# A change to a kernel

A Trainium2 kernel in raw Bass. Each change is traced through the code before it is run; then its result is given, and at the end why.

## The inputs

From the reference program:

~~~python
kernel_name = 'mk_gnn_preln_d4_gnn_r32_7301e0'
~~~

The reference program's inputs, by name, type and shape:

~~~text
x: float32 [3125, 128]
src: int32 [50000]
dst: int32 [50000]
edge_weight: float32 [50000]
L0_gnn_W: float32 [4, 128]
L0_gnn_a: float32 [4, 256]
L2_gnn_W1: float32 [8, 128, 64]
L2_gnn_a1: float32 [8, 128]
L2_gnn_W2: float32 [512, 128]
L2_gnn_a2: float32 [256]
L3_gnn_W1: float32 [128, 256]
L3_gnn_b1: float32 [256]
L3_gnn_g1: float32 [256]
L3_gnn_be1: float32 [256]
L3_gnn_W2: float32 [256, 256]
L3_gnn_b2: float32 [256]
L3_gnn_g2: float32 [256]
L3_gnn_be2: float32 [256]
L3_gnn_W3: float32 [256, 128]
L3_gnn_b3: float32 [128]
~~~

## The kernel

This version passes the check below. Parts that the changes do not touch are left out, as marked.

~~~python
from contextlib import ExitStack
import concourse.bass as bass
from concourse import mybir
F32 = mybir.dt.float32
F16 = mybir.dt.float16
BF16 = mybir.dt.bfloat16
I32 = mybir.dt.int32
ALU = mybir.AluOpType
ACT = mybir.ActivationFunctionType
AX = mybir.AxisListType
P = 128
N = 3125
D = 128
E = 50000
NB = -(-N // P)
# ... lines 16 to 24 left out
class Ctx:
    spent = []
    def __init__(self, nc, stack, stage):
        self.nc, self.stack, self.stage, self.sems = nc, stack, stage, []
# ... lines 29 to 31 left out
    def sb(self, name, shape, dt=F32):
        return self.stack.enter_context(self.nc.sbuf_tensor(f"{self.stage}_{name}", shape, dt))
# ... lines 34 to 36 left out
    def gather_sem(self, name):
        self.by_gather.append(self.sem(name))
# ... lines 39 to 41 left out
    def sem(self, name):
        self.sems.append(self.nc.alloc_semaphore(f"{self.stage}_{name}"))
        return self.sems[-1]
# ... lines 45 to 49 left out
    for sem in Ctx.spent:
        if sem in Ctx.by_gather:
# ... lines 52 to 54 left out
def prepare_edges(nc, src, dst, range_dram, K, h, gam, feat, sums, passed, rec_dram):
    with ExitStack() as stack:
# ... lines 57 to 73 left out
        v, rows_ready, turned, spread = c.sem("v"), c.sem("rows_ready"), c.sem("turned"), c.sem("spread")
        diag_ready, out_ready, stored, fetched = c.sem("diag_ready"), c.sem("out_ready"), c.sem("stored"), c.sem("fetched")
        kept, made = c.gather_sem("kept"), c.sem("made")
# ... lines 77 to 93 left out
        def _(pool):
# ... lines 95 to 101 left out
            for b in range(NB):
                pool.wait_ge(made, b // RECORD_GROUP + 1)
                pool.indirect_dma_start(rec_dram, bass.IndirectOffsetOnAxis(ap=K["order"][:, b:b + 1], axis=0),
                                        feat[:, b, 0, :], None).then_inc(kept, 16)
            pool.wait_ge(kept, 16 * NB)
        @block.vector
        def _(dve):
            done = [0]
            def step(ins):
                done[0] += 1
                ins.then_inc(v, 1)
                dve.wait_ge(v, done[0])
# ... lines 114 to 145 left out
            dve.wait_ge(spread, 1)
# ... lines 147 to 167 left out
        def _(pe):
# ... lines 169 to 178 left out
            last.then_inc(spread, 1)
# ... lines 180 to 189 left out
        self.eng, self.sem, self.n = eng, sem, 0
# ... lines 191 to 196 left out
        self.tile, self.sem, self.n = tile, sem, 0
# ... lines 198 to 203 left out
        self.eng, self.sem, self.n = eng, sem, 0
# ... lines 205 to 237 left out
def layer_norm(nc, K, h, stage, sums, passed, w, a_all, wa, w_dram, a_dram):
    with ExitStack() as stack:
        c = Ctx(nc, stack, stage)
        heads, _, F = w_dram.shape
        sq = c.sb("sq", [P, NB, D])
        product = c.sb("product", [P, heads, 2, F])
        mean, var, rstd = c.sb("mean", [P, NB]), c.sb("var", [P, NB]), c.sb("rstd", [P, NB])
# ... lines 245 to 249 left out
        def _(dve):
            step = Chain(dve, v)
            step(dve.tensor_reduce(mean[:, :], x[:, :, :], AX.X, ALU.add))
            step(dve.tensor_scalar(mean[:, :], mean[:, :], 1.0 / D, None, ALU.mult))
            step(dve.tensor_tensor(hd, x[:, :, :], mean[:, :].unsqueeze(2).to_broadcast([P, NB, D]), ALU.subtract))
            step(dve.tensor_tensor(sq[:, :, :], hd, hd, ALU.mult))
            step(dve.tensor_reduce(var[:, :], sq[:, :, :], AX.X, ALU.add))
            step(dve.tensor_scalar(var[:, :], var[:, :], 1.0 / D, 1e-5, ALU.mult, ALU.add))
# ... lines 258 to 272 left out
        def _(act):
# ... lines 274 to 276 left out
            act.activation(rstd[:, :], var[:, :], ACT.Sqrt).then_inc(a, 1)
HIGH_BITS = -4096
TANH_ONE = 7.99881172180175781
def halves(step, dve, a, high, low):
    step(dve.tensor_scalar(high.bitcast(I32), a.bitcast(I32), HIGH_BITS, None, ALU.bitwise_and))
    step(dve.tensor_tensor(low, a, high, ALU.subtract))
def product_error(step, dve, p, error, a2, b2, tmp):
    (ah, al), (bh, bl) = a2, b2
    step(dve.tensor_tensor(error, ah, bh, ALU.mult))
    step(dve.tensor_tensor(error, error, p, ALU.subtract))
# ... lines 287 to 289 left out
def add_product_once(step, dve, out, c, p, error, s, t, u):
    step(dve.tensor_tensor(s, p, c, ALU.add))
    step(dve.tensor_tensor(t, s, p, ALU.subtract))
    step(dve.tensor_tensor(u, s, t, ALU.subtract))
    step(dve.tensor_tensor(u, p, u, ALU.subtract))
    step(dve.tensor_tensor(t, c, t, ALU.subtract))
# ... lines 296 to 298 left out
class Division:
    GROUP = 5
    GROUPS = NB // GROUP
    def __init__(self, c, a, b, small, big):
        self.a, self.b = a, b
        self.inv, self.bh, self.bl = small
        self.q, self.qh, self.ql, self.m, self.high, self.low = big
# ... lines 306 to 309 left out
    def on_vector(self, step, dve):
# ... lines 311 to 313 left out
        def high_part(g):
# ... lines 315 to 317 left out
            for w in (bh, bl):
                step(dve.tensor_tensor(self.at(m, g), self.at(qh, g), wide(w, g), ALU.mult))
                step(dve.tensor_tensor(self.at(a, g), self.at(a, g), self.at(m, g), ALU.subtract))
        def low_part(g):
            for n, product in enumerate((self.high, self.low)):
                dve.wait_ge(self.lowered, 2 * g + n + 1)
                step(dve.tensor_tensor(self.at(a, g), self.at(a, g), self.at(product, g), ALU.subtract))
# ... lines 325 to 354 left out
def root_once(step, dve, root, v, cols):
    inv, rh, rl, e, m = (t[:, :] for t in cols)
    r, v = root[:, :], v[:, :]
    for last in (False, True):
# ... lines 359 to 362 left out
        step(dve.tensor_tensor(e, v, m, ALU.subtract))
        step(dve.scalar_tensor_tensor(m, rh, 2.0, rl, ALU.mult, ALU.mult))
        step(dve.tensor_tensor(e, e, m, ALU.subtract))
        step(dve.tensor_tensor(m, rl, rl, ALU.mult))
        step(dve.tensor_tensor(e, e, m, ALU.subtract))
        step(dve.scalar_tensor_tensor(m, e, 0.5, inv, ALU.mult, ALU.mult))
# ... lines 369 to 399 stand in the diff
        marks = []
        division = Division(c, h, root, cols[0:3], big)
        block = stack.enter_context(nc.Block())
# ... lines 403 to 415 stand in the diff
            step(dve.tensor_scalar(h, h, 0.0, None, ALU.max))
        if beside is not None:
            @block.gpsimd
            def _(pool):
# ... lines 420 to 426 stand in the diff
    heads = w_col.shape[1]
    LANES, RING, STRIPS = 8, 4, 7
    with ExitStack() as stack:
        c = Ctx(nc, stack, "once")
# ... lines 431 to 444 left out
        acc, s, t, u = (c.sb(n, [P, 2, NB, LANES])[:, :, :, :] for n in ("acc", "s", "t", "u"))
# ... lines 446 to 449 left out
        ones, spread, record_made, numbered, parted = (c.sem(n) for n in ("ones", "spread", "record_made", "numbered", "parted"))
# ... lines 451 to 460 left out
        def _(pool):
            put_records(pool, K, table, PUT_BEFORE, ET, listed)
# ... lines 463 to 472 left out
            wait_landed(pool, listed, ET)
            pool.wait_ge(stored, 16 * NB)
        @block.tensor
        def _(pe):
# ... lines 477 to 493 left out
            for k in range(heads):
                last = pe.transpose(s_bank[0:PARTS3, k * P:(k + 1) * P], split[:, k, :, :].rearrange("p a b -> p (a b)"), ident16[:, :])
            last.then_inc(spread, 1)
# ... lines 497 to 540 left out
        def _(dve):
            step = Chain(dve, v)
            def errors(k):
                dve.wait_ge(scaled, k + 1)
                for half in range(2):
                    at = slice(half * HALF, (half + 1) * HALF)
                    step(dve.tensor_scalar(part.bitcast(I32), hh[:, at].bitcast(I32), HIGH_BITS, None, ALU.bitwise_and))
                    for side in range(2):
# ... lines 549 to 553 left out
                        step(dve.scalar_tensor_tensor(es, part, ah[:, k, side:side + 1], p_rows[:, k % 2, side, at], ALU.mult, ALU.subtract))
                        step(dve.scalar_tensor_tensor(es, part, al[:, k, side:side + 1], es, ALU.mult, ALU.add))
                    step(dve.tensor_tensor(part, hh[:, at], part, ALU.subtract))
# ... lines 557 to 562 left out
            def sums(k):
                dve.wait_ge(taken, STRIPS * (4 * k + 5))
                step(dve.tensor_copy(acc, p[:, :, :, 0:LANES]))
                for i in range(1, D // LANES):
                    at = slice(i * LANES, (i + 1) * LANES)
                    add_product_once(step, dve, acc, acc, p[:, :, :, at], e[:, :, :, at], s, t, u)
                dve.sem_inc(added, 1)
                for w in (4, 2, 1):
                    two = acc[:, :, :, 0:2 * w].rearrange("p s b (l t) -> p s b l t", t=2)
# ... lines 572 to 574 left out
                    if w > 1:
                        step(dve.tensor_copy(acc[:, :, :, 0:w], s[:, :, :, 0:w]))
# ... lines 577 to 592 left out
            for k in range(3):
                step(dve.tensor_copy(split[:, :, k, :], own[:, :, :]))
                if k < 2:
                    step(dve.tensor_tensor(own[:, :, :], own[:, :, :], split[:, :, k, :], ALU.subtract))
            dve.sem_inc(parted, 1)
            dve.memset(y_flat, 0.0)
# ... lines 599 to 605 stand in the diff
LOAD_ROWS = SLOT_ROWS // 4
GROUP_E = 8
GROUPS_E = 49
ROUND_MAGIC = 12582912.0
TOP_DEGREE = 4000.0
# ... lines 611 to 613 left out
PARTS3 = 3 * NB
def read_edges(nc, src, dst, weight, low_dram, K):
    with ExitStack() as stack:
        c = Ctx(nc, stack, "lists")
        src_i, dst_i = c.sb("src_i", [P, 4, P], I32), c.sb("dst_i", [P, 4, P], I32)
# ... lines 619 to 623 left out
        saved, spread = c.sem("saved"), c.sem("spread")
# ... lines 625 to 634 left out
        def _(sp):
# ... lines 636 to 643 left out
            for k in range(4):
                at = slice(k * 98 * P, (k + 1) * 98 * P)
                sp.dma_start(K["low_wide"][:, at], broadcast(low_dram[at])).then_inc(spread, 16)
            sp.wait_ge(spread, 64)
# ... lines 648 to 671 left out
def count_before(nc, K):
# ... lines 673 to 675 left out
    with ExitStack() as stack:
        c = Ctx(nc, stack, "count")
        hot = c.sb("hot", [P, RING, GROUP_E, P], F16)
        iota_i = c.sb("iota_i", [P, P], I32)
        iota_h = c.sb("iota_h", [P, P], F16)
        iota_p_i = c.sb("iota_p_i", [P, 1], I32)
# ... lines 682 to 734 left out
def order_nodes(nc, K, row_dram):
    ON_DVE = 12
    with ExitStack() as stack:
        c = Ctx(nc, stack, "order")
        node, node_i = c.sb("node", [P, NB]), c.sb("node_i", [P, NB], I32)
# ... lines 740 to 744 left out
        iota_i, iota_b, iota_l = c.sb("iota_i", [P, P], I32), c.sb("iota_b", [P, NB]), c.sb("iota_l", [P, P])
# ... lines 746 to 761 left out
        turned, saved, spread, spread_heard = c.sem("turned"), c.sem("saved"), c.sem("spread"), c.sem("spread_heard")
        gathered, based = c.sem("gathered"), c.sem("based")
        degree = K["carry"][:, GROUPS_E, :]
        marks = {}
# ... lines 766 to 781 left out
        def split_count(step, dve, out_r, out_k, a):
            step(dve.tensor_scalar(out_k, a, 1.0 / 2048, ROUND_MAGIC, ALU.mult, ALU.add))
            step(dve.tensor_scalar(out_k, out_k, -ROUND_MAGIC, 2048.0, ALU.add, ALU.mult))
            step(dve.tensor_tensor(out_r, a, out_k, ALU.subtract))
        @block.vector
        def _(dve):
# ... lines 788 to 793 left out
            step(dve.tensor_tensor(key[:, :], key[:, :], node[:, :], ALU.subtract))
            step(dve.tensor_scalar(low_key[:, :], key[:, :], -1.0, None, ALU.mult))
            marks["key"] = step.n
# ... lines 797 to 803 left out
            marks["turned"] = step.n
            dve.wait_ge(spread, 16)
# ... lines 806 to 820 left out
            marks["hot"] = step.n
            dve.wait_ge(gathered, 1)
            step(dve.tensor_copy(deg_s[:, :], p_valued[:, 2 * NB:3 * NB]))
            step(dve.tensor_tensor(deg_s[:, :], deg_s[:, :], p_valued[:, 3 * NB:4 * NB], ALU.add))
            marks["deg_s"] = step.n
# ... lines 826 to 833 left out
            marks["most"] = step.n
            dve.wait_ge(based, 1)
            step(dve.tensor_copy(base_row[:, :], p_base[:, 0:NB + 1]))
            step(dve.tensor_copy(K["ends"][:, :], p_ends[0:PARTS3, 0:2]))
# ... lines 838 to 841 left out
            step(dve.tensor_copy(K["passes"][:, :], total[:, :]))
# ... lines 843 to 848 left out
            step(dve.tensor_tensor(K["before"][:, :, 0:GROUP_E, :], K["before"][:, :, 0:GROUP_E, :],
                                   full.unsqueeze(2).to_broadcast([P, GROUPS_E, GROUP_E, NB]), ALU.add))
        @block.tensor
        def _(pe):
            pe.wait_ge(v, marks["key"])
            pe.transpose(p_turn[0:NB, 0:P], key[:, :], K["ident"][:, :]).then_inc(turned, 1)
            pe.wait_ge(v, marks["hot"])
# ... lines 856 to 858 left out
            last.then_inc(gathered, 1)
            pe.wait_ge(v, marks["deg_s"])
            pe.transpose(p_turn[0:NB, P:2 * P], deg_s[:, :], K["ident"][:, :]).then_inc(turned, 1)
            pe.wait_ge(shaped, 3)
            pe.wait_ge(v, marks["most"])
            clear(pe, K, p_base, NB + 1)
            clear(pe, K, p_ends, 2)
            for k in range(2):
                add_product(pe, p_base[:, 0:NB + 1], most_wide[:, k, :], below[:, :])
                add_product(pe, p_ends[0:PARTS3, 0:1], below3[:, :, :].rearrange("p a c -> p (a c)"), most_two[:, k:k + 1])
                last = add_product(pe, p_ends[0:PARTS3, 1:2], upto3[:, :, :].rearrange("p a c -> p (a c)"), most_two[:, k:k + 1])
            last.then_inc(based, 1)
        @block.sync
        def _(sp):
            sp.wait_ge(v, marks["turned"])
            sp.dma_start(row_dram.rearrange("(b p) -> b p", p=P), turned_sb[:, :]).then_inc(saved, 16)
            sp.wait_ge(saved, 16)
            sp.dma_start(key_row[:, :], broadcast(row_dram)).then_inc(spread, 16)
            sp.wait_ge(spread, 16)
# ... lines 878 to 884 left out
def wait_landed(eng, landed, count):
    for k in range(IN_FLIGHT):
        eng.wait_ge(landed[k], 16 * ((count - k + IN_FLIGHT - 1) // IN_FLIGHT))
def put_records(pool, K, table, first, end, listed):
    for t in range(first, end):
        lanes = min(P, E - t * P)
        pool.indirect_dma_start(table, bass.IndirectOffsetOnAxis(ap=K["place"][0:lanes, t:t + 1], axis=0),
                                K["record"][0:lanes, t, :], None).then_inc(listed[t % IN_FLIGHT], 16)
        K["spacing"].keep(pool)
def blank_table(nc, K, table):
    n_passes = nc.values_load(K["passes"][0:1, 0:1], min_val=1, max_val=MOST_PASSES)
    with nc.Fori(0, n_passes) as turn:
        with ExitStack() as stack:
            blanked = Ctx(nc, stack, "blank").sem("blanked")
            with nc.Block() as block:
                @block.sync
                def _(sp):
                    blank = K["zero"].bitcast(I32)[0:LOAD_ROWS, 0:2 * P]
                    sp.dma_start(slot_rows(table, turn), blank.unsqueeze(1).to_broadcast([LOAD_ROWS, 4, 2 * P])).then_inc(blanked, 16)
                    sp.wait_ge(blanked, 16)
# ... lines 905 to 910 stand in the diff
        ident16 = c.sb("ident16", [P, P], F16)
# ... lines 912 to 917 stand in the diff
        zeroed, gathered = c.sem("zeroed"), c.lanes("gathered")
        x = K["x"]
        block = stack.enter_context(nc.Block())
        tiles = GROUPS_E * GROUP_E
        def low_of(t):
            return K["low_wide"][:, t * P:(t + 1) * P]
        @block.gpsimd
        def _(pool):
# ... lines 926 to 931 left out
            for b in range(NB):
                pool.indirect_dma_start(x[:, b, :], None, x_dram, bass.IndirectOffsetOnAxis(ap=K["order"][:, b:b + 1], axis=0),
                                        bounds_check=N - 1, oob_is_err=False).then_inc(gathered[b % IN_FLIGHT], 16)
                K["spacing"].keep(pool)
            wait_landed(pool, gathered, NB)
        @block.vector
# ... lines 938 to 944 stand in the diff
                step(dve.tensor_tensor(picked[:, g % 2, :, :, :], view, hot, ALU.mult))
                dve.sem_inc(taken, 1)
# ... lines 947 to 952 stand in the diff
                if q >= EQUAL:
                    pe.wait_ge(masked, q - EQUAL + 1)
                bank = p_equal[q % EQUAL]
                pe.matmul(bank[:, :], ident16[:, :], earlier[:, :, :].rearrange("p a b -> p (a b)"), start=True, stop=True)
# ... lines 957 to 1017 left out
def ball_points(nc, K, feat, h, gam):
    with ExitStack() as stack:
        c = Ctx(nc, stack, "ball")
        big = [c.sb(f"big{k}", [P, NB, D])[:, :, :] for k in range(6)]
        acc = c.sb("acc", [P, NB, 16])
        norm, th, s2 = c.sb("norm", [P, NB]), c.sb("th", [P, NB]), c.sb("s2", [P, NB])
        cols = [c.sb(f"col{k}", [P, NB]) for k in range(5)]
        v, a = c.sem("v"), c.sem("a")
        marks = []
        division = Division(c, h[:, :, :], norm, cols[0:3], big)
        block = stack.enter_context(nc.Block())
        def wide(t):
            return t[:, :].unsqueeze(2).to_broadcast([P, NB, D])
        @block.vector
# ... lines 1032 to 1038 stand in the diff
            step(dve.tensor_scalar(norm[:, :], norm[:, :], 1e-15, None, ALU.max))
            step(dve.tensor_scalar(cols[0][:, :], norm[:, :], 20.0, None, ALU.min))
            marks.append(step.n)
            dve.wait_ge(a, 3)
            near, e, m = cols[0][:, :], cols[1][:, :], cols[2][:, :]
            step(dve.tensor_scalar(e, e, 1.0, None, ALU.add))
            step(dve.reciprocal(e, e))
            step(dve.tensor_scalar(e, e, -2.0, 1.0, ALU.mult, ALU.add))
            step(dve.tensor_tensor(e, e, th[:, :], ALU.subtract))
            step(dve.scalar_tensor_tensor(m, near, 1.0, e, ALU.is_ge, ALU.mult))
            step(dve.tensor_tensor(th[:, :], th[:, :], m, ALU.add))
            step(dve.scalar_tensor_tensor(th[:, :], norm[:, :], TANH_ONE, th[:, :], ALU.is_ge, ALU.max))
# ... lines 1051 to 1057 stand in the diff
            step(dve.tensor_scalar(gam[:, :], gam[:, :], 2.0, None, ALU.mult))
            step(dve.tensor_scalar(feat[:, :, 0, D], gam[:, :], -1.0, None, ALU.add))
        @block.scalar
        def _(act):
            act.wait_ge(v, marks[0])
            act.activation(norm[:, :], s2[:, :], ACT.Sqrt).then_inc(a, 1)
            act.wait_ge(v, marks[1])
            act.activation(th[:, :], norm[:, :], ACT.Tanh).then_inc(a, 1)
            act.activation(cols[1][:, :], cols[0][:, :], ACT.Exp, scale=2.0).then_inc(a, 1)
            division.on_scalar(act)
def blend_and_count(nc, c, table, rec_dram, ct_dram, K, passed, sums, turn):
    PART, PARTS_KEPT, LAG = 8, 13, 3
# ... lines 1070 to 1075 left out
    raw, row_f = c.sb("raw", [LOAD_ROWS, 4, 2 * P], I32), c.sb("row_f", [LOAD_ROWS, 2, 4, P])
    live, weight = c.sb("live", [P, SLOT_ROWS]), c.sb("weight", [P, SLOT_ROWS])
    here, ends = c.sb("here", [PARTS3, SLOT_ROWS], BF16), c.sb("ends", [PARTS3, SLOT_ROWS])
    slot, when_i = c.sb("slot", [P, SLOT_ROWS], I32), c.sb("when_i", [P, SLOT_ROWS], I32)
    when, chunk_row = c.sb("when", [P, SLOT_ROWS]), c.sb("chunk_row", [1, SLOT_ROWS], I32)
# ... lines 1081 to 1085 left out
    gathered = [c.gather_sem(f"gathered{k}") for k in range(PARTS_KEPT)]
# ... lines 1087 to 1100 left out
    with nc.Block() as block:
        @block.gpsimd
        def _(pool):
            pool.iota(when_i[:, :], [[1, SLOT_ROWS]], base=0, channel_multiplier=0).then_inc(counting, 1)
            pool.wait_ge(ready, 1)
            for t in range(SLOT_ROWS):
# ... lines 1107 to 1109 left out
                pool.indirect_dma_start(got[:, t % KEPT, :], None, rec_dram,
                                        bass.IndirectOffsetOnAxis(ap=slot[:, t:t + 1], axis=0)).then_inc(gathered[part % PARTS_KEPT], 16)
# ... lines 1112 to 1114 left out
        def _(dve):
# ... lines 1116 to 1118 left out
            step(dve.tensor_scalar(ends[:, :], when[0:PARTS3, :], K["ends"][:, 1:2], None, ALU.is_lt))
            step(dve.scalar_tensor_tensor(here[:, :], when[0:PARTS3, :], K["ends"][:, 0:1], ends[:, :], ALU.is_ge, ALU.mult))
# ... lines 1121 to 1135 left out
            def add_row(t):
                part = t // PART
                if t % PART == 0:
                    dve.wait_ge(gathered[part % PARTS_KEPT], 16 * PART * (part // PARTS_KEPT + 1))
# ... lines 1140 to 1179 left out
        def _(pe):
# ... lines 1181 to 1184 left out
            pe.matmul(p_reach[:, 0:SLOT_ROWS], K["reach_rows"][:, :], here[:, :], start=True, stop=True)
# ... lines 1186 to 1211 left out
        def _(sp):
            sp.dma_start(raw[:, :, :], slot_rows(table, turn)).then_inc(loaded, 16)
# ... lines 1214 to 1218 left out
def add_midpoints(nc, K, sums):
    top = 1.0 - 1e-7
    with ExitStack() as stack:
# ... lines 1222 to 1230 left out
        def _(dve):
            step = Chain(dve, v)
            den, sign, n2, norm, u, w, t, inv, lg = (cols[n][:, :] for n in cols)
# ... lines 1234 to 1274 left out
        def _(act):
            n2, norm, u, t, lg = (cols[n][:, :] for n in ("n2", "norm", "u", "t", "lg"))
# ... lines 1277 to 1397 left out
def sum_neighbours(nc, c, table, rec_dram, K, s_rows, passed, y, turn):
    PART, HELD = 8, 8
# ... lines 1400 to 1424 left out
    gathered = [c.gather_sem(f"gathered{k}") for k in range(HELD)]
    when, here = got[:, HELD * PART - 1, 0:SLOT_ROWS], got[0:PARTS3, HELD * PART - 2, :].bitcast(BF16)[:, 0:SLOT_ROWS]
    when_i, counting = slot, c.sem("counting")
    def wait_gathered(eng, part):
        eng.wait_ge(gathered[part % HELD], (part // HELD + 1) * 16 * PART)
    def rows_of(part):
        return slice(part % HELD * PART, (part % HELD + 1) * PART)
    with nc.Block() as block:
        @block.sync
        def _(sp):
            sp.dma_start(raw[:, :, :], slot_rows(table, turn)).then_inc(loaded, 16)
        @block.gpsimd
        def _(pool):
            pool.iota(when_i[:, :], [[1, SLOT_ROWS]], base=0, channel_multiplier=0).then_inc(counting, 1)
            pool.wait_ge(ready, 1)
            for part in range(first_part[SETS]):
                if part == HELD - 1:
                    pool.wait_ge(turned, 3)
                for t in range(part * PART, (part + 1) * PART):
                    if t >= HELD * PART:
                        pool.wait_ge(added, t - HELD * PART + 1)
                    pool.indirect_dma_start(got[:, t % (HELD * PART), :], None, rec_dram,
                                            bass.IndirectOffsetOnAxis(ap=slot[:, t:t + 1], axis=0)).then_inc(gathered[part % HELD], 16)
# ... lines 1448 to 1451 left out
        def _(pe):
# ... lines 1453 to 1457 left out
            pe.matmul(p_reach[:, 0:SLOT_ROWS], K["reach_rows"][:, :], here, start=True, stop=True).then_inc(turned, 1)
# ... lines 1459 to 1537 left out
def finish_once(nc, K, y):
    heads = 4
    with ExitStack() as stack:
# ... lines 1541 to 1556 left out
        def _(dve):
# ... lines 1558 to 1563 left out
            def subtract_high(k):
                for part in (bh, bl):
                    step(dve.tensor_tensor(m, qh, wide(part, k), ALU.mult))
                    step(dve.tensor_tensor(head(k), head(k), m, ALU.subtract))
            def subtract_low(k):
                for n, product in enumerate((low_high, low_low)):
                    dve.wait_ge(products, 2 * k + n + 1)
                    step(dve.tensor_tensor(head(k), head(k), product, ALU.subtract))
# ... lines 1572 to 1659 left out
def first_layer(nc, K, table, listed, rec_dram, w_dram, a_dram):
    heads = w_dram.shape[0]
    with ExitStack() as stack:
        c = Ctx(nc, stack, "first")
        passed = c.sb("passed", [P, 1])
        s_rows = c.sb("s_rows", [PARTS3, heads, P], BF16)
        y = c.sb("y", [P, NB, heads, D + 1])
        with ExitStack() as inner:
            ci = Ctx(nc, inner, "scored")
# ... lines 1669 to 1675 stand in the diff
                def _(sp):
                    sp.dma_start(w_all[:, :, 0:D], broadcast(w_dram)).then_inc(kept, 16)
                    sp.dma_start(w_col[:, :], w_dram.rearrange("h f -> f h"), allow_slow_non_contiguous=True).then_inc(kept, 16)
                    sp.dma_start(a_col[:, :, :], a_dram.rearrange("h (t f) -> f h t", t=2), allow_slow_non_contiguous=True).then_inc(kept, 16)
                    sp.wait_ge(kept, 48)
            scores_once(nc, K, h, w_all, w_col, a_col, s_col, d_col, s_rows, y, passed, table, listed, rec_dram)
        end_layer(nc)
        n_passes = nc.values_load(K["passes"][0:1, 0:1], min_val=1, max_val=MOST_PASSES)
        with nc.Fori(0, n_passes) as turn:
            with ExitStack() as s:
                sum_neighbours(nc, Ctx(nc, s, "sum"), table, rec_dram, K, s_rows, passed, y, turn)
            end_pass(nc)
        finish_once(nc, K, y)
def sort_edges(nc, K, stack, src, dst, weight, low_dram, row_dram, x_dram, table, listed):
    tiles = GROUPS_E * GROUP_E
    kept = Ctx(nc, stack, "edges")
    K.update(record=kept.sb("record", [P, 4 * P, 2], I32), place=kept.sb("place", [P, tiles], I32),
             order=kept.sb("order", [P, NB], I32), reach=kept.sb("reach", [P, NB]), ends=kept.sb("ends", [PARTS3, 2]),
             passes=kept.sb("passes", [1, 1], I32), reach_rows=kept.sb("reach_rows", [PARTS3, P], BF16),
             number=kept.sb("number", [PARTS3, 1], BF16))
    with ExitStack() as inner:
        ci = Ctx(nc, inner, "sort")
        K.update(hi=ci.sb("hi", [P, 4 * P], F16), low=ci.sb("low", [P, 4 * P], F16), low_wide=ci.sb("low_wide", [P, tiles * P], F16),
                 block=ci.sb("block", [P, tiles, NB], F16), iota_p=ci.sb("iota_p", [P, 1]),
                 carry=ci.sb("carry", [P, GROUPS_E + 1, NB]), before=ci.sb("before", [P, GROUPS_E, GROUP_E + 1, NB], F16),
                 home=ci.sb("home", [P, GROUPS_E, 2, NB], F16))
# ... lines 1702 to 1705 left out
        blank_table(nc, K, table)
        place_edges(nc, K, x_dram)
    spread_parts(nc, K, "reach", K["reach"][:, :].unsqueeze(1), K["reach_rows"][:, :].unsqueeze(1))
    number_chunks(nc, K)
def project_heads(nc, K, h, w, wa, rows, s_col, s_rows, rec_dram, h_dram):
    _, heads, F = w.shape
    WIDTH = heads * (F + 1)
    with ExitStack() as stack:
# ... lines 1714 to 1722 left out
        parted, spread = c.sem("parted"), c.sem("spread")
        v, ones, kept, stored = c.sem("v"), c.sem("ones"), c.sem("kept"), c.gather_sem("stored")
        block = stack.enter_context(nc.Block())
        @block.sync
        def _(sp):
            sp.dma_start(h_dram.rearrange("(b p) f -> p b f", p=P), h[:, :, :]).then_inc(kept, 16)
            sp.wait_ge(kept, 16)
# ... lines 1730 to 1741 left out
        def _(pe):
# ... lines 1743 to 1758 left out
            for k in range(heads):
                last = pe.transpose(spread_bank[0:PARTS3, k * P:(k + 1) * P], split[:, k, :, :].rearrange("p a b -> p (a b)"), ident16[:, :])
            last.then_inc(spread, 1)
# ... lines 1762 to 1775 left out
        def _(dve):
# ... lines 1777 to 1784 left out
            for k in range(3):
                step(dve.tensor_copy(split[:, :, k, :], own[:, :, :]))
                if k < 2:
                    step(dve.tensor_tensor(own[:, :, :], own[:, :, :], split[:, :, k, :], ALU.subtract))
            dve.sem_inc(parted, 1)
            dve.wait_ge(spread, 1)
            step(dve.tensor_copy(s_rows[:, :, :], spread_bank[0:PARTS3, 0:heads * P].rearrange("q (k l) -> q k l", l=P)))
def attend_rows(nc, c, table, rec_dram, ct_dram, cs_dram, K, s_rows, passed, own, y, turn):
    heads, F1 = y.shape[2], y.shape[3]
    WIDTH = heads * F1
    BUFS, ROWS = 3, 13
# ... lines 1796 to 1799 left out
    live, slot = c.sb("live", [P, SLOT_ROWS]), c.sb("slot", [P, SLOT_ROWS], I32)
    here, ends = c.sb("here", [PARTS3, SLOT_ROWS], BF16), live[0:PARTS3, :]
    when, when_i = c.sb("when", [P, SLOT_ROWS]), slot
    chunk_wide, chunk_ids = c.sb("chunk_wide", [1, SLOT_ROWS]), c.sb("chunk_ids", [1, SLOT_ROWS // IDS], I32)
    got = c.sb("got", [P, BUFS, ROWS, WIDTH + heads])
    spare = got[0:LOAD_ROWS, BUFS - 1, :, :].rearrange("p r f -> p (r f)")
    raw = spare.bitcast(I32)[:, 0:8 * P].rearrange("p (q x) -> p q x", q=4)
# ... lines 1807 to 1819 left out
    spread, kept, leaked, exped, factors = (c.sem(n) for n in ("spread", "kept", "leaked", "exped", "factors"))
    scaled, weighed, added = c.sem("scaled"), c.sem("weighed"), c.sem("added")
    gathered = [c.gather_sem(f"gathered{k}") for k in range(BUFS)]
    with nc.Block() as block:
        @block.sync
        def _(sp):
            sp.dma_start(raw[:, :, :], slot_rows(table, turn)).then_inc(loaded, 16)
# ... lines 1827 to 1841 left out
        def _(pool):
            pool.iota(when_i[:, :], [[1, SLOT_ROWS]], base=0, channel_multiplier=0).then_inc(counting, 1)
            pool.wait_ge(ready, 1)
            for n in range(SETS):
                buf = n % BUFS
                for r in range(ROWS):
# ... lines 1848 to 1850 left out
                    pool.indirect_dma_start(got[:, buf, r, :], None, rec_dram,
                                            bass.IndirectOffsetOnAxis(ap=slot[:, t:t + 1], axis=0)).then_inc(gathered[buf], 16)
        @block.tensor
        def _(pe):
# ... lines 1855 to 1857 left out
            pe.matmul(p_reach[:, 0:SLOT_ROWS], K["reach_rows"][:, :], here[:, :], start=True, stop=True).then_inc(turned, 1)
            pe.matmul(p_chunk[0:1, 0:SLOT_ROWS], K["number"][:, :], here[:, :], start=True, stop=True).then_inc(turned, 1)
            for h in range(heads):
                if h >= 4:
                    pe.wait_ge(kept, h - 3)
                pe.matmul(p_own[h % 4][:, 0:SLOT_ROWS], s_rows[:, h, :], here[:, :], start=True, stop=True).then_inc(spread, 1)
# ... lines 1864 to 1871 left out
            pe.wait_ge(kept, heads)
# ... lines 1873 to 1889 left out
        def _(dve):
# ... lines 1891 to 1908 left out
            dve.wait_ge(kept, heads)
            regs = [dve.alloc_register(f"row_of{k}") for k in range(ID_REGS)]
            one_id = dve.alloc_register("one_id")
            def leak(n):
                buf, at = n % BUFS, slice(n * ROWS, (n + 1) * ROWS)
                dve.wait_ge(gathered[buf], (n // BUFS + 1) * 16 * ROWS)
# ... lines 1915 to 1956 left out
            step(dve.tensor_copy(K["out_deg"][:, :], degrees[:, 0:NB]))
# ... lines 1958 to 1960 left out
        def _(act):
            act.preload_act_table(ACT.Exp)
            for h in range(heads):
                act.wait_ge(spread, h + 1)
                act.copy(own[:, h, :], p_own[h % 4][:, 0:SLOT_ROWS]).then_inc(kept, 1)
# ... lines 1966 to 2096 left out
def attend_last(nc, K, h_dram, back_dram, row3_dram, ct_dram):
# ... lines 2098 to 2100 left out
    with ExitStack() as stack:
# ... lines 2102 to 2107 left out
        acc = [[c.ps(f"acc{s}{b}") for b in range(3)] for s in range(2)]
# ... lines 2109 to 2111 left out
        v, spread, by_act, by_dve, factors = (c.sem(n) for n in ("v", "spread", "by_act", "by_dve", "factors"))
# ... lines 2113 to 2141 left out
        def _(pe):
            pe.wait_ge(returned, 16)
            for m, at, w in strips():
# ... lines 2145 to 2149 left out
                last.then_inc(spread, 1)
# ... lines 2151 to 2166 left out
        def _(act):
# ... lines 2168 to 2172 left out
            for m, at, w in strips():
                if m % 2 == 0:
                    act.wait_ge(spread, m + 1)
# ... lines 2176 to 2200 left out
        def _(dve):
            step = Chain(dve, v)
            step(dve.tensor_scalar(none[:, :], K["out_deg"][:, :], 0.5, None, ALU.is_lt))
            dve.wait_ge(returned, 16)
            step(dve.tensor_scalar(bias[:, :], d_col, -1.0, None, ALU.mult))
            for m, at, w in strips():
                if m % 2 == 1:
                    dve.wait_ge(spread, m + 1)
# ... lines 2209 to 2211 left out
            def mean(i):
# ... lines 2213 to 2249 left out
    heads, _, F = w1_dram.shape
# ... lines 2251 to 2292 left out
def fourth_layer(nc, K, ct_dram, cs_dram, row_dram, p_dram, out_dram):
    RING = 10
    TAIL = N - (NB - 1) * P
    with ExitStack() as stack:
# ... lines 2297 to 2305 left out
        mean, var, root = c.sb("mean", [P, NB]), c.sb("var", [P, NB]), c.sb("root", [P, NB])
# ... lines 2307 to 2311 left out
        stats, moments = c.sb("stats", [P, 4, 7, 6]), c.sb("moments", [P, 4, 2])
# ... lines 2313 to 2321 left out
        v, rooted, weights, saved, spread = (c.sem(n) for n in ("v", "rooted", "weights", "saved", "spread"))
# ... lines 2323 to 2339 left out
        def _(sp):
# ... lines 2341 to 2354 left out
            sp.dma_start(inv_row[:, :], broadcast(row_dram)).then_inc(spread, 16)
# ... lines 2356 to 2475 left out
        def _(act):
# ... lines 2477 to 2492 left out
            def take_root(k):
                act.wait_ge(measured, k + 1)
                act.activation(rstd[:, k:k + 1], moments[:, k, 1:2], ACT.Sqrt).then_inc(rooted, 1)
            for g in range(STRIPS):
                at, n = strip_blocks(g)
                act.wait_ge(squared, g + 1)
                act.activation(root[:, at:at + n], var[:, at:at + n], ACT.Sqrt).then_inc(rooted, 1)
# ... lines 2500 to 2531 left out
        def _(dve):
# ... lines 2533 to 2535 left out
            def low_part(s, g):
# ... lines 2537 to 2539 left out
                step(dve.tensor_tensor(z2[s % 2][:, at:at + count, 1, :], whole[:, n % 2, 0:count * P].rearrange("p (b f) -> p b f", f=P),
                                       z2[s % 2][:, at:at + count, 0, :], ALU.subtract))
                dve.sem_inc(split, 1)
            def take_turns(turns):
                for i, (s, g) in enumerate(turns):
# ... lines 2545 to 2550 left out
                    else:
                        step(dve.tensor_tensor(out.rearrange("p (b f) -> p b f", f=P), turn_bank[:, 0:count * P].rearrange("p (b f) -> p b f", f=P),
                                               wide_of(K["inv_in"][:, at:at + count], count), ALU.mult))
# ... lines 2554 to 2567 left out
            def measure(use, rows, k):
# ... lines 2569 to 2571 left out
                step(dve.bn_aggr(moments[:, k, :], stats[:, k, :, :].rearrange("p a b -> p (a b)")))
                step(dve.tensor_scalar(moments[:, k, 1:2], moments[:, k, 1:2], 1e-5, None, ALU.add))
# ... lines 2574 to 2577 left out
            def normalise(o):
                measure(f"hidden{o}", two[o], o)
                invert_root(o)
                for m, at, w in strips():
                    step(dve.tensor_scalar(two[o][:, at:at + w], two[o][:, at:at + w], moments[:, o, 0:1], rstd[:, o:o + 1], ALU.subtract, ALU.mult))
# ... lines 2583 to 2586 left out
            inverse_degree(step, dve, inv, K["out_deg"])
# ... lines 2588 to 2591 left out
            for g in range(STRIPS):
                at, n = strip_blocks(g)
                xg, hg, sg = x[:, at:at + n, :], h[:, 0:n, :], sq[:, 0:n, :]
                step(dve.tensor_reduce(mean[:, at:at + n], xg, AX.X, ALU.add))
                step(dve.tensor_scalar(mean[:, at:at + n], mean[:, at:at + n], 1.0 / D, None, ALU.mult))
                step(dve.tensor_tensor(hg, xg, wide_of(mean[:, at:at + n], n), ALU.subtract))
                step(dve.tensor_tensor(sg, hg, hg, ALU.mult))
                step(dve.tensor_reduce(var[:, at:at + n], sg, AX.X, ALU.add))
                step(dve.tensor_scalar(var[:, at:at + n], var[:, at:at + n], 1.0 / D, 1e-5, ALU.mult, ALU.add))
                dve.sem_inc(squared, 1)
                dve.wait_ge(rooted, g + 1)
                step(dve.reciprocal(root[:, at:at + n], root[:, at:at + n]))
                step(dve.tensor_tensor(hg, hg, wide_of(root[:, at:at + n], n), ALU.mult))
                step(dve.tensor_scalar(hg, hg, 0.0, None, ALU.max))
                step(dve.tensor_scalar(z2[0][:, at:at + n, 0, :], hg, SPLIT, None, ALU.mult))
                step(dve.scalar_tensor_tensor(z2[0][:, at:at + n, 1, :], hg, SPLIT, z2[0][:, at:at + n, 0, :], ALU.mult, ALU.subtract))
# ... lines 2608 to 2610 left out
            dve.wait_ge(spread, 16)
# ... lines 2612 to 2636 left out
            for o in range(2):
                invert_root(2 + o)
                step(dve.tensor_tensor(gain[:, o:o + 1], rstd[:, 2 + o:3 + o], g2[:, o:o + 1], ALU.mult))
                step(dve.tensor_tensor(offset[:, o:o + 1], moments[:, 2 + o, 0:1], gain[:, o:o + 1], ALU.mult))
                step(dve.tensor_tensor(offset[:, o:o + 1], be2[:, o:o + 1], offset[:, o:o + 1], ALU.subtract))
# ... lines 2642 to 2673 left out
def gnn_kernel(nc, x, src, dst, edge_weight, l0_w, l0_a, l2_w1, l2_a1, l2_w2, l2_a2, w1, b1, g1, be1, w2, b2, g2, be2, w3, b3, out):
    def scratch(name, size, dt):
        return nc.dram_tensor(name, [size], dt).ap()
    ct, cs = scratch("ct", NP * NP, F16), scratch("cs", NP * NP, F16)
    inv_row = scratch("inv_row", NP, F32)
    ranges = scratch("ranges", 512, I32)
    rec = nc.dram_tensor("rec", [NP, RECORD], F32).ap()
    rec1 = nc.dram_tensor("rec1", [NP, D + 1], F32).ap()
    table = nc.dram_tensor("table", [MOST_PASSES * SLOTS, 2], I32).ap()
    h2 = nc.dram_tensor("h2", [NP, D], F32).ap()
    back = nc.dram_tensor("back", [NP, 2 * D], F32).ap()
    row3 = nc.dram_tensor("row3", [NP, D + 3], F32).ap()
    rec2 = nc.dram_tensor("rec2", [NP, 8 * (D // 2 + 1) + 8], F32).ap()
    low, key = scratch("low", 4 * P * P, F16), scratch("key", NP, F32)
    with ExitStack() as stack:
# ... lines 2689 to 2694 stand in the diff
            listed = kept.lanes("listed")
            K["spacing"] = Spacing(kept.sb("pause", [P, 4])[:, :], kept.sem("paused"))
            sort_edges(nc, K, inner, src, dst, edge_weight, low, key, x, table, listed)
            end_layer(nc)
            first_layer(nc, K, table, listed, rec, l0_w, l0_a)
            second_layer(nc, K, src, dst, ranges, table, rec1, ct)
            end_layer(nc)
            third_layer(nc, K, table, rec2, h2, back, row3, ct, cs, l2_w1, l2_a1, l2_w2, l2_a2)
# ... lines 2703 to 2708 left out
def kernel(**inputs):
# ... lines 2710 to 2714 left out
    for name in _INS:
# ... lines 2716 to 2719 left out
        args.append(nc.dram_tensor(f"in_{name}_dram", a.shape, mybir.dt.from_np(a.dtype), kind="ExternalInput").ap())
    args.append(nc.dram_tensor("out_0_dram", (N, D), F32, kind="ExternalOutput").ap())
# ... lines 2722 to 2724 left out
~~~

## The check

Each version is built for the chip and then run in the instruction-level simulator with its race detector on. The run must end, and the outputs must be finite and agree with the reference within bounds. A version can fail by a data race, a semaphore race, a deadlock, NaN or inf, wrong values, a read of memory that it has not written, or a refusal by the build. The simulator fills memory that was never written with NaN and refuses most reads of bytes that still belong to an earlier tile. The race detector takes semaphore waits and drains, with what follows from them, as order. Queue order serves between TensorE's matmuls and transposes, except in the row-tile case below; on another engine it does not order a compute instruction's write after an earlier compute instruction's read, whatever the distance. It also counts as data races, when nothing orders them, two engines on one PSUM bank and 32-partition quadrant, reads included; two matmuls from different row tiles of one tiling mode into one bank and quadrant; and two Pool instructions in which different Q7 cores both read or both write the same 16 partitions, the cores being counted from each operand's start partition. A wait on an engine's compute instruction covers its earlier compute instructions. Most reads of SBUF or PSUM bytes last written under another tensor's name are refused, padding included.

## Change 1, to the kernel above

~~~diff
--- before.py
+++ after.py
@@ -369,31 +369,53 @@
         step(dve.tensor_tensor(r, r, m, ALU.add))
 def sum_by_lanes(step, dve, a, acc, out):
     step(dve.tensor_tensor(acc[:, :, :], a[:, :, 0:16], a[:, :, 16:32], ALU.add))
+    yield
     for k in range(2, 8):
         step(dve.tensor_tensor(acc[:, :, :], acc[:, :, :], a[:, :, 16 * k:16 * k + 16], ALU.add))
+        yield
     for w in (8, 4):
         four = acc[:, :, 0:2 * w].rearrange("p b (u t l) -> p b u t l", t=2, l=4)
         for u in range(w // 4):
             step(dve.tensor_tensor(acc[:, :, 4 * u:4 * u + 4], four[:, :, u, 0, :], four[:, :, u, 1, :], ALU.add))
+            yield
     step(dve.tensor_tensor(acc[:, :, 0:1], acc[:, :, 0:1], acc[:, :, 1:2], ALU.add))
+    yield
     step(dve.tensor_tensor(acc[:, :, 2:3], acc[:, :, 2:3], acc[:, :, 3:4], ALU.add))
+    yield
     step(dve.tensor_tensor(out[:, :].unsqueeze(2), acc[:, :, 0:1], acc[:, :, 2:3], ALU.add))
+    yield
 def sum_by_windows(step, dve, a, acc, out):
     win = a.rearrange("p b (w s) -> p b w s", s=32)
     four = acc[:, :, 0:4]
     step(dve.tensor_tensor(four, win[:, :, :, 0], win[:, :, :, 1], ALU.add))
+    yield
     for s in range(2, 32):
         step(dve.tensor_tensor(four, four, win[:, :, :, s], ALU.add))
+        yield
     o = out[:, :].unsqueeze(2)
     step(dve.tensor_tensor(o, acc[:, :, 0:1], acc[:, :, 1:2], ALU.add))
+    yield
     for w in (2, 3):
         step(dve.tensor_tensor(o, o, acc[:, :, w:w + 1], ALU.add))
-def layer_norm_once(nc, K, h, stage, beside=None):
+        yield
+def centre_and_square(step, dve, x, mean, var, h, squares, acc):
+    for _ in sum_by_lanes(step, dve, x, acc, mean):
+        yield
+    step(dve.tensor_scalar(mean[:, :], mean[:, :], 1.0 / D, None, ALU.mult))
+    step(dve.tensor_tensor(h, x, mean[:, :].unsqueeze(2).to_broadcast([P, NB, D]), ALU.subtract))
+    yield
+    step(dve.tensor_tensor(squares, h, h, ALU.mult))
+    yield
+    for _ in sum_by_windows(step, dve, squares, acc, var):
+        yield
+    step(dve.tensor_scalar(var[:, :], var[:, :], 1.0 / D, 1e-5, ALU.mult, ALU.add))
+def layer_norm_once(nc, K, h, stage, beside=None, moments=None):
     with ExitStack() as stack:
         c = Ctx(nc, stack, stage)
         big = [c.sb(f"big{k}", [P, NB, D])[:, :, :] for k in range(6)]
         acc = c.sb("acc", [P, NB, 16])
-        mean, var, root = c.sb("mean", [P, NB]), c.sb("var", [P, NB]), c.sb("root", [P, NB])
+        mean, var = moments or (c.sb("mean", [P, NB]), c.sb("var", [P, NB]))
+        root = c.sb("root", [P, NB])
         cols = [c.sb(f"col{k}", [P, NB]) for k in range(5)]
         v, a = c.sem("v"), c.sem("a")
         x = K["x"]
@@ -403,13 +425,12 @@
         @block.vector
         def _(dve):
             step = Chain(dve, v)
-            sum_by_lanes(step, dve, x[:, :, :], acc, mean)
-            step(dve.tensor_scalar(mean[:, :], mean[:, :], 1.0 / D, None, ALU.mult))
-            step(dve.tensor_tensor(h, x[:, :, :], mean[:, :].unsqueeze(2).to_broadcast([P, NB, D]), ALU.subtract))
-            step(dve.tensor_tensor(big[0], h, h, ALU.mult))
-            sum_by_windows(step, dve, big[0], acc, var)
-            step(dve.tensor_scalar(var[:, :], var[:, :], 1.0 / D, 1e-5, ALU.mult, ALU.add))
-            marks.append(step.n)
+            if moments is None:
+                for _ in centre_and_square(step, dve, x[:, :, :], mean, var, h, big[0], acc):
+                    pass
+                marks.append(step.n)
+            else:
+                step(dve.tensor_tensor(h, x[:, :, :], mean[:, :].unsqueeze(2).to_broadcast([P, NB, D]), ALU.subtract))
             dve.wait_ge(a, 1)
             root_once(step, dve, root, var, cols)
             division.on_vector(step, dve)
@@ -420,7 +441,8 @@
                 beside(pool)
         @block.scalar
         def _(act):
-            act.wait_ge(v, marks[0])
+            if moments is None:
+                act.wait_ge(v, marks[0])
             act.activation(root[:, :], var[:, :], ACT.Sqrt).then_inc(a, 1)
             division.on_scalar(act)
 def scores_once(nc, K, h, w_all, w_col, a_col, s_col, d_col, s_rows, y, passed, table, listed, rec_dram):
@@ -599,7 +621,7 @@
             dve.wait_ge(spread, 1)
             step(dve.tensor_copy(s_rows[:, :, :], s_bank[0:PARTS3, 0:heads * P].rearrange("q (k l) -> q k l", l=P)))
 IN_FLIGHT = 4
-PUT_BEFORE = 66
+PUT_BEFORE = 50
 SLOT_ROWS = 416
 SLOTS = SLOT_ROWS * P
 MOST_PASSES = -(-(E + ET) // SLOT_ROWS)
@@ -905,6 +927,7 @@
         end_pass(nc)
 def place_edges(nc, K, x_dram):
     EQUAL, FOUND = 3, 3
+    FIRST_NORM, NORM_STEPS = 23, 2
     with ExitStack() as stack:
         c = Ctx(nc, stack, "place")
         earlier = c.sb("earlier", [P, 4, P], F16)
@@ -912,6 +935,7 @@
         same = c.sb("same", [P, EQUAL, 4, P], F16)
         picked = c.sb("picked", [P, 2, GROUP_E, 2, NB])
         place = c.sb("place", [P, 2, GROUP_E, 2])
+        centred, squares, acc = c.sb("centred", [P, NB, D]), c.sb("squares", [P, NB, D]), c.sb("acc", [P, NB, 16])
         p_equal = [c.ps(f"p_equal{k}") for k in range(EQUAL)]
         p_found = [c.ps(f"p_found{k}") for k in range(FOUND)]
         begun, v, equal, masked, found, taken = (c.sem(n) for n in ("begun", "v", "equal", "masked", "found", "taken"))
@@ -938,7 +962,14 @@
         def _(dve):
             step = Chain(dve, v)
             step(dve.tensor_copy(ident16[:, :], K["ident"][:, :]))
+            mean, var = K["moments"]
+            norm = centre_and_square(step, dve, x[:, :, :], mean, var, centred[:, :, :], squares[:, :, :], acc)
             for g in range(GROUPS_E):
+                if g == FIRST_NORM:
+                    wait_landed(dve, gathered, NB)
+                if g >= FIRST_NORM:
+                    for _ in range(NORM_STEPS):
+                        next(norm, None)
                 dve.wait_ge(found, g + 1)
                 hot = K["block"][:, g * GROUP_E:(g + 1) * GROUP_E, :].unsqueeze(2).to_broadcast([P, GROUP_E, 2, NB])
                 view = p_found[g % FOUND][:, 0:GROUP_E * 2 * NB].rearrange("p (t a b) -> p t a b", a=2, b=NB)
@@ -947,6 +978,8 @@
                 step(dve.tensor_reduce(place[:, g % 2, :, :], picked[:, g % 2, :, :, :], AX.X, ALU.add))
                 step(dve.scalar_tensor_tensor(K["place"][:, g * GROUP_E:(g + 1) * GROUP_E], place[:, g % 2, :, 0], float(P),
                                               place[:, g % 2, :, 1], ALU.mult, ALU.add))
+            for _ in norm:
+                pass
         @block.tensor
         def _(pe):
             def compare(q):
@@ -1032,7 +1065,8 @@
         def _(dve):
             step = Chain(dve, v)
             step(dve.tensor_tensor(big[0], h[:, :, :], h[:, :, :], ALU.mult))
-            sum_by_windows(step, dve, big[0], acc, s2)
+            for _ in sum_by_windows(step, dve, big[0], acc, s2):
+                pass
             marks.append(step.n)
             dve.wait_ge(a, 1)
             root_once(step, dve, norm, s2, cols)
@@ -1051,7 +1085,8 @@
             step(dve.tensor_tensor(h[:, :, :], h[:, :, :], wide(th), ALU.mult))
             division.on_vector(step, dve)
             step(dve.tensor_tensor(big[0], h[:, :, :], h[:, :, :], ALU.mult))
-            sum_by_lanes(step, dve, big[0], acc, s2)
+            for _ in sum_by_lanes(step, dve, big[0], acc, s2):
+                pass
             step(dve.tensor_scalar(s2[:, :], s2[:, :], -1.0, 1.0, ALU.mult, ALU.add))
             step(dve.tensor_scalar(s2[:, :], s2[:, :], 1e-15, None, ALU.max))
             step(dve.reciprocal(gam[:, :], s2[:, :]))
@@ -1669,7 +1704,7 @@
             s_col, d_col = ci.sb("s_col", [P, heads, NB]), ci.sb("d_col", [P, heads, NB])
             h = ci.sb("h", [P, NB, D])[:, :, :]
             w_all, w_col, a_col = ci.sb("w_all", [P, heads, D + 1]), ci.sb("w_col", [P, heads]), ci.sb("a_col", [P, heads, 2])
-            layer_norm_once(nc, K, h, "norm0", beside=lambda pool: put_records(pool, K, table, 0, PUT_BEFORE, listed))
+            layer_norm_once(nc, K, h, "norm0", lambda pool: put_records(pool, K, table, 0, PUT_BEFORE, listed), K["moments"])
             kept = ci.sem("kept")
             with nc.Block() as block:
                 @block.sync
@@ -2689,6 +2724,7 @@
         c = Ctx(nc, stack, "kept")
         K = {"x": c.sb("x", [P, NB, D]), "pad": c.sb("pad", [P, NB]), "zero": c.sb("zero", [P, 512], BF16),
              "ident": c.sb("ident", [P, P]), "out_deg": c.sb("out_deg", [P, NB]), "inv_in": c.sb("inv_in", [P, NB])}
+        K["moments"] = (K["out_deg"], K["inv_in"])
         load_nodes(nc, K, x)
         with ExitStack() as inner:
             kept = Ctx(nc, inner, "table")
~~~

### Trace

1. The hunks in order:
   - `sum_by_lanes` and `sum_by_windows` become generators. `centre_and_square` is new. `layer_norm_once` gains `moments`.
   - Its vector block either drains the generator or only subtracts the mean. Its scalar wait on `marks[0]` becomes conditional.
   - `PUT_BEFORE` goes from 66 to 50.
   - `place_edges` gains `centred`, `squares`, `acc`, a DVE wait on `gathered`, two norm steps per group from g = 23, and a drain at the end.
   - `ball_points` drains both generators.
   - `first_layer` passes `K["moments"]`, which aliases `out_deg` and `inv_in`.

2. Is every generator consumed? A bare call would now emit nothing. The printed callers are two in `ball_points`, each under `for _ in ...: pass`, and two inside `centre_and_square`, each under a `for`. `centre_and_square` itself is drained in `layer_norm_once` when `moments is None`, and in `place_edges` by `next` and then `for _ in norm: pass`. Any caller in left-out lines cannot be checked. All printed ones are consumed.

3. The yields, counted:
   - `sum_by_lanes`: 1 + 6 + (2 + 1) + 3 = 13.
   - The subtract and the square add 2, giving 15.
   - `sum_by_windows`: 1 + 30 + 1 + 2 = 34, giving 49.
   - The final `var` scaling runs on the 50th `next`.

   Groups 23 to 48 are 26 trips of 2, so 52 calls. At g = 23 the first two lane additions are emitted. At g = 29 calls 13 and 14 emit the mean, then its scaling and the subtract. At g = 47 call 50 emits the scaling of `var` and ends; `next(norm, None)` absorbs the end. The whole chain is emitted exactly once.

4. Does interleaving break dependence inside the chain? Every arithmetic operation still goes through the same `step`, which is `Chain(dve, v)`, on one engine. The Trainium skill says VectorE's drain alone does not make a same-engine read after write safe, so the waits belonging to `step` matter. They accompany each new instruction just as they do the old ones. `acc`, `centred` and `squares` are fresh names used by DVE alone. `acc` passes from lane use to window use after `mean` has been produced, and the first window addition writes columns 0:4 before they are read.

5. Could extra increments of `v` wake another engine early? Until g = 23 the counts are unchanged. The printed cross-engine semaphores in this DVE loop are `taken`, `found` and `gathered`; `dve.sem_inc(taken, 1)` still follows the multiply that reads `p_found`. Other `v` waits in the left-out tensor lines cannot be seen. On printed lines nothing counts group steps through `v`.

6. Are the bytes of `x` ready at g = 23? `pool.indirect_dma_start(x[:, b, :], ...)` increments `gathered[b % IN_FLIGHT]` by 16 for b = 0 to 24. `wait_landed(dve, gathered, NB)` asks for 16·7 = 112 on lane 0 and 16·6 = 96 on lanes 1 to 3. Lane 0 receives b = 0, 4, ..., 24, seven transfers; the others receive six each. These are the full final counts, so an early share of a later DMA cannot satisfy the wait. The skill page on DMA says only the full increment means that the data landed, which is what this asks for.

7. What about rows skipped by `bounds_check=N - 1`? The last block has 3125 − 24·128 = 53 real rows. Their initial fill is in the left-out lines before the gather, near `zeroed`. That fill must precede the gathers, which overwrite the same tensor, so fill, gather, `gathered`, DVE is a chain reaching the new read. The old norm read the same padded rows too, so this is no new set of bytes.

8. Can DVE and Pool wait on each other? The new DVE wait needs only the 25 gathers. The printed Pool loop has `K["spacing"].keep(pool)` and no wait on `taken` or a group step. PE may stall behind `taken`, but the printed gathers do not depend on PE. The earlier Pool lines are left out, so a cycle is not shown.

9. Do the borrowed tensors hold live data? `mean` is written to `out_deg` and `var` to `inv_in` during `place_edges`. The printed write of `out_deg` is `tensor_copy(K["out_deg"], degrees)` in `attend_rows`, in a later layer, and its printed reads come after that. `inv_in` has a printed read only in `fourth_layer`; its writer is left out. Should that writer run before `place_edges`, the inverse would be lost, but no printed line says so. Between `place_edges` and `first_layer`, the printed calls are `spread_parts` on `reach`, `number_chunks` and `end_layer`.

10. The removed scalar wait: ACT's `activation(root, var, ACT.Sqrt)` starts at once. `var` was finished by DVE in the earlier `place_edges` block, drained before that block ends, so it is complete before this block opens. DVE's new first step writes only `h` and reads `mean`; it does not touch `root` or `var`. `dve.wait_ge(a, 1)` still precedes `root_once`. `big[0]` is no longer used for squares and goes to `Division` as a work buffer. With `moments=None`, the mark and wait both remain.

11. Space per partition in `place_edges`, in bytes:
   - Kept: 12800 + 100 + 1024 + 512 + 100 + 100 + 16 = 14652.
   - Edges: 4096 + 1568 + 100 + 100 + 8 + 4 + 256 + 2 = 6134.
   - Sort: 1024 + 1024 + 100352 + 19600 + 4 + 5000 + 22050 + 4900 = 153954.
   - Place, old: 1024 + 256 + 3072 + 3200 + 128 = 7680.
   - New: 12800 + 12800 + 1600 = 27200.

   The total is 209620. The skill page on SBUF gives 224 KiB less 16 KiB, which is 212992. A little over 3,000 bytes remain; padding each of the 31 tensors to 32 bytes takes under 1,000. It fits on the printed allocations.

12. `PUT_BEFORE` = 50: `beside` puts tiles 0 to 49, and `scores_once` starts at the same constant and runs to `ET`. The same 391 transfers occur, with lane `t % IN_FLIGHT` unchanged, so `wait_landed(pool, listed, ET)` keeps its totals.

13. The new operands are fp32 SBUF elementwise operations with forms already used on DVE, and the arithmetic order is preserved. The riskiest access is DVE's read of `x` during placement, closed by `wait_landed(dve, gathered, NB)`. Residual doubts are the unseen writer of `inv_in`, unseen callers and the narrow space margin. The forecast is a pass.

Verdict before the run: it passes the check (chance of passing: 79 in 100).

### Result

The version passed the check. It also gave the right result on a Trainium2 chip.

## Why change 1 passed

A near version read memory that it had not written, or went out of bounds:

~~~text
RuntimeError: Attempt to read data for sbuf tensor ball_s2 (id: 173) accessed memory that's potentially conflicting with
  - norm1_col0 (line 33, 
~~~

From that version to this one (the hunks that bear on the fault; 5 others are left out):

~~~diff
--- before.py
+++ after.py
@@ -1065,5 +1066,6 @@
             step = Chain(dve, v)
             step(dve.tensor_tensor(big[0], h[:, :, :], h[:, :, :], ALU.mult))
-            sum_by_windows(step, dve, big[0], acc, s2)
+            for _ in sum_by_windows(step, dve, big[0], acc, s2):
+                pass
             marks.append(step.n)
             dve.wait_ge(a, 1)
@@ -1084,5 +1086,6 @@
             division.on_vector(step, dve)
             step(dve.tensor_tensor(big[0], h[:, :, :], h[:, :, :], ALU.mult))
-            sum_by_lanes(step, dve, big[0], acc, s2)
+            for _ in sum_by_lanes(step, dve, big[0], acc, s2):
+                pass
             step(dve.tensor_scalar(s2[:, :], s2[:, :], -1.0, 1.0, ALU.mult, ALU.add))
             step(dve.tensor_scalar(s2[:, :], s2[:, :], 1e-15, None, ALU.max))
~~~

The change makes `sum_by_lanes` and `sum_by_windows` generators, so a bare call emits no instruction at all. That is a fact of the code. The place easiest to break is therefore an old caller that the feature does not otherwise touch: `ball_points`. It is kept right by `for _ in sum_by_windows(step, dve, big[0], acc, s2):` with `pass`, and by the same loop round `sum_by_lanes`. All 34 window additions and 13 lane additions are then emitted.

The near version had the bare calls. Its message names a read of `ball_s2` whose bytes are potentially conflicting with `norm1_col0`: nothing had written `s2` under its own name, so the bytes still counted as an earlier tensor's. The refused read is likely `act.activation(norm[:, :], s2[:, :], ACT.Sqrt)`, the first printed one after the missing sum; the message does not name the instruction. The deciding rule is the check's: most reads of SBUF or PSUM bytes last written under another tensor's name are refused.

The other risk is reading `x` too early during placement. `wait_landed(dve, gathered, NB)` asks for 112 on lane 0 and 96 on the other three, the full totals of 25 gathers. The Trainium skill's DMA page says that only the full increment means the data landed.

The trace in hindsight. The forecast was right. Step 2 decided it: it asked whether every generator is consumed and found both `ball_points` calls under a loop, which is exactly where the near version failed. Step 3's 13, 15 and 49 yields and 52 calls recount correctly, as do step 6's 112 and 96 and step 11's 209620 bytes.

Steps 4, 5, 7, 8 and 9 rested partly on left-out lines: the body of `Chain`, waits on `v`, the fill of `x`, earlier Pool lines and the writer of `inv_in`. The pass settles these doubts for the check, the space margin included; the right result on the chip settles the values there.

To carry over. When a helper that emits instructions is turned into a generator, check that every caller drains it, the callers outside the new feature included; a bare call emits nothing and leaves its output unwritten.
